# A change to a kernel

A Trainium2 kernel in raw Bass. Each change is traced through the code before it is run; then its result is given, and at the end why.

## The inputs

From the reference program:

~~~python
kernel_name = 'mk_macaron_d4_jaxref_r8_1ab274'
~~~

The reference program's inputs, by name, type and shape:

~~~text
L0_attn_x: float32 [1, 2048, 128]
L0_attn_w_qkv: float32 [128, 384]
L0_attn_w_out: float32 [128, 128]
L0_attn_pos_bias: float32 [44, 16]
L0_attn_scale_embed: float32 [44, 8]
L0_attn_if_gain: float32 [16]
L0_ffn_w_gate: float32 [352, 128]
L0_ffn_w_up: float32 [352, 128]
L0_ffn_w_down: float32 [128, 352]
L1_attn_wq: float32 [128, 128]
L1_attn_bq: float32 [128]
L1_attn_wk: float32 [128, 128]
L1_attn_bk: float32 [128]
L1_attn_wv: float32 [128, 128]
L1_attn_bv: float32 [128]
L1_attn_wo: float32 [128, 128]
L1_attn_bo: float32 [128]
L1_ffn_wqkv: float32 [2, 128, 1536]
L1_ffn_q_scale: float32 [2, 64]
L1_ffn_k_scale: float32 [2, 64]
L1_ffn_wo: float32 [2, 512, 128]
L1_ffn_ln_g: float32 [2, 128]
L1_ffn_ln_b: float32 [2, 128]
L1_ffn_w1: float32 [2, 128, 682]
L1_ffn_b1: float32 [2, 682]
L1_ffn_w2: float32 [2, 341, 128]
L1_ffn_b2: float32 [2, 128]
L2_attn_Wq: float32 [128, 128]
L2_attn_bq: float32 [128]
L2_attn_Wk: float32 [128, 128]
L2_attn_bk: float32 [128]
L2_attn_Wv: float32 [128, 128]
L2_attn_bv: float32 [128]
L2_attn_Wo: float32 [128, 128]
L2_attn_bo: float32 [128]
L2_ffn_w_router: float32 [8, 128]
L2_ffn_w1: float32 [128, 2048]
L2_ffn_w2: float32 [2048, 128]
L3_attn_Wq: float32 [128, 128]
L3_attn_bq: float32 [128]
L3_attn_Wk: float32 [128, 128]
L3_attn_bk: float32 [128]
L3_attn_Wv: float32 [128, 128]
L3_attn_bv: float32 [128]
L3_attn_Wp: float32 [128, 128]
L3_attn_bp: float32 [128]
L3_attn_rel_bias_table: float32 [32, 16]
L3_ffn_Wr: float32 [128, 8]
L3_ffn_br: float32 [8]
L3_ffn_W1: float32 [8, 128, 512]
L3_ffn_b1: float32 [8, 512]
L3_ffn_W2: float32 [8, 512, 128]
L3_ffn_b2: float32 [8, 128]
~~~

## The kernel

This version passes the check below. Parts that the changes do not touch are left out, as marked.

~~~python
from contextlib import ExitStack
import numpy as np
import concourse.bass as bass
from concourse import mybir
ALU = mybir.AluOpType
ACT = mybir.ActivationFunctionType
AXX = mybir.AxisListType.X
F32 = mybir.dt.float32
BF16 = mybir.dt.bfloat16
I32 = mybir.dt.int32
N = 2048
NT = 16
OFFS = list(range(41)) + [128, 48, 192]
NJ = len(OFFS)
PAD = 192
NEG = -1.0e30
MAGIC = 1.5 * 2.0 ** 22
SPLIT = 2.0 ** 22 + 1.0
NSTAGE = 12
START = 0
ONES = float(np.frombuffer(np.array([0x3F803F80], np.uint32).tobytes(), np.float32)[0])
def const_arrays():
# ... lines 23 to 63 left out
    c["c_rot8"] = np.tile(np.stack([np.concatenate([co, co]), np.concatenate([-si, si])], 1), (16, 1, 1)).astype(f)
# ... lines 65 to 67 left out
    hot = np.zeros((32, 2, 384), f)
    neg = np.zeros((16, 2, 384), f)
# ... lines 70 to 79 left out
class Queue:
    def __init__(self, sem):
        self.sem, self.count, self.items, self.waited = sem, 0, [], {}
    def wait(self, *tokens):
        for t in tokens:
            if not t:
                continue
            if isinstance(t, list):
                self.wait(*t)
            elif self.waited.get(t[0].num, 0) < t[1]:
                self.waited[t[0].num] = t[1]
                self.items.append(lambda e, t=t: e.wait_ge(t[0], t[1]))
    def do(self, fn, *tokens):
        self.wait(*tokens)
        self.count += 1
        self.items.append(lambda e: fn(e).then_inc(self.sem, 1))
        return (self.sem, self.count)
    def now(self):
        return (self.sem, self.count) if self.count else None
    def tt(self, o, a, b, op, *w):
        return self.do(lambda e: e.tensor_tensor(o, a, b, op), *w)
    def ts(self, o, a, s1, s2, op0, op1, *w):
        if op1 is None:
            return self.do(lambda e: e.tensor_scalar(o, a, s1, None, op0), *w)
        return self.do(lambda e: e.tensor_scalar(o, a, s1, s2, op0, op1), *w)
    def stt(self, o, a, s, b, op0, op1, *w):
        return self.do(lambda e: e.scalar_tensor_tensor(o, a, s, b, op0, op1), *w)
    def red(self, o, a, op, *w, neg=None, mag=None):
        return self.do(lambda e: e.tensor_reduce(o, a, AXX, op, negate=neg, apply_absolute_value=mag), *w)
    def copy(self, o, a, *w):
        return self.do(lambda e: e.tensor_copy(o, a), *w)
    def act(self, o, a, f, *w, bias=0.0, scale=1.0, acc=None):
        return self.do(lambda e: e.activation(o, a, f, bias=bias, scale=scale, accum_out=acc), *w)
    def fill(self, o, v, *w):
        return self.do(lambda e: e.memset(o, v), *w)
    def recip(self, o, a, *w):
        return self.do(lambda e: e.reciprocal(o, a), *w)
    def mm(self, parts, *w):
        def fn(e):
            for o, l, r, a, z in parts:
                last = e.matmul(o, l, r, start=a, stop=z, skip_group_check=True)
            return last
        return self.do(fn, *w)
    def tr(self, parts, ident, *w):
        def fn(e):
            for o, a in parts:
                k = a.shape[0]
                last = e.transpose(o, a, ident[0:k, 0:k])
            return last
        return self.do(fn, *w)
class DmaSem:
    def __init__(self, sem):
        self.sem, self.count = sem, 0
    def load(self, q, o, a, *w):
        q.wait(*w)
        self.count += 16
        q.items.append(lambda e: e.dma_start(o, a).then_inc(self.sem, 16))
        return (self.sem, self.count)
class Arena:
    def __init__(self, t, size):
        self.t, self.size, self.at = t, size, 0
    def f32(self, *shape, parts=128):
        n = int(np.prod(shape))
        a = self.t[0:parts, self.at:self.at + n]
        self.at += n + (n & 1)
        assert self.at <= self.size, ("arena", self.at, self.size)
        return shaped(a, shape)
    def bf16(self, *shape, parts=128):
        n = int(np.prod(shape))
        m = (n + 1) // 2
        a = self.t[0:parts, self.at:self.at + m].bitcast(BF16)
        self.at += m + (m & 1)
        assert self.at <= self.size, ("arena", self.at, self.size)
        return shaped(a[:, 0:n], shape)
def shaped(a, shape):
    if len(shape) == 1:
        return a
    names = "abcd"[:len(shape)]
    return a.rearrange("p (%s) -> p %s" % (" ".join(names), " ".join(names)),
                       **{x: s for x, s in zip(names[1:], shape[1:])})
def bc(a, shape, *at):
    for x in at:
        a = a.unsqueeze(x)
    return a.broadcast_to(list(shape))
class Prog:
    pass
def build(nc, I, out, scr, stop=NSTAGE):
    ctx = ExitStack()
    with ctx:
        def sb(name, n):
            return ctx.enter_context(nc.sbuf_tensor(name, [128, n], F32))
        def sem(name):
            return ctx.enter_context(nc.semaphore(name))
        g = Prog()
        g.I, g.scr = I, scr
        g.X = shaped(sb("X", 2048)[:, :], (NT, 128))
        g.XN = shaped(sb("XN", 2048)[:, :], (NT, 128))
        g.XT = sb("XT", 2052)
        g.C = sb("C", 128 * 4 + 16 + 128)
        g.identb = ctx.enter_context(nc.sbuf_tensor("identb", [128, 128], BF16))
# ... lines 180 to 185 left out
        ps = ctx.enter_context(nc.psum_tensor("ps", [128, 4096], F32))
        g.ps = ps
        g.bank = [ps[:, 512 * b:512 * b + 512] for b in range(8)]
        g.free = [None] * 8
        V, A, G, P, S = (Queue(sem(n)) for n in ("s_dve", "s_act", "s_pool", "s_pe", "s_sp"))
        g.V, g.A, g.G, g.P, g.S = V, A, G, P, S
        g.l0_ready = False
        g.d_x, g.d_c, g.d_w, g.d_out, g.d_scr, g.d_w2 = (
            DmaSem(sem(n)) for n in ("d_x", "d_c", "d_w", "d_out", "d_scr", "d_w2"))
        g.d_st = [DmaSem(sem("d_st%d" % i)) for i in range(2)]
        g.d_ms = [DmaSem(sem("d_ms%d" % i)) for i in range(4)]
        g.d_ps = [DmaSem(sem("d_ps%d" % i)) for i in range(4)]
        g.d_h, g.d_r, g.d_b = (DmaSem(sem(n)) for n in ("d_h", "d_r", "d_b"))
# ... lines 199 to 213 left out
        t = g.d_out.load(S, out, g.X, g.V.now(), g.A.now(), g.G.now())
        S.wait(t, *[(d.sem, d.count) for d in [g.d_scr] + g.d_ps])
        block = ctx.enter_context(nc.Block())
        @block.vector
        def _(e):
            for f in V.items:
                f(e)
        @block.scalar
        def _(e):
            for f in A.items:
                f(e)
        @block.gpsimd
        def _(e):
            for f in G.items:
                f(e)
        @block.tensor
        def _(e):
            for f in P.items:
                f(e)
        @block.sync
        def _(e):
            for f in S.items:
                f(e)
        assert max(q.count for q in (V, A, G, P, S)) < 60000
def barrier(g):
    tokens = [q.now() for q in (g.V, g.A, g.G, g.P)]
    for q in (g.V, g.A, g.G, g.P, g.S):
        q.wait(*tokens)
    g.free = [None] * 8
def normalize(g, src, dst, *w):
    V, G = g.V, g.G
    ready = {}
    out = []
    def statistics(c):
        tiles = range(4 * c, 4 * c + 4)
        ts = [V.do(lambda e, i=i: e.bn_stats(g.st[:, i, :], src[:, i, :]), *w) for i in tiles]
        for i, t in zip(tiles, ts):
            t = V.do(lambda e, i=i: e.bn_aggr(g.mv[:, i, :], g.st[:, i, :]), t)
        cols = slice(4 * c, 4 * c + 4)
        t = V.ts(g.rs[:, cols], g.mv[:, cols, 1], 1e-5, None, ALU.add, None, t)
        ready[c] = G.tt(g.rs[:, cols], g.rs[:, cols], g.half[:, cols], ALU.pow, t, g.t_half)
    def apply(c):
        for i in range(4 * c, 4 * c + 4):
            out.append(V.ts(dst[:, i, :], src[:, i, :], g.mv[:, i, 0:1], g.rs[:, i:i + 1], ALU.subtract, ALU.mult,
                            ready[c]))
# ... lines 259 to 264 left out
def turn(g, src, dst, ready, scale=None, bias=None, shifted=False, banks=(0, 1)):
    A, V, P = g.A, g.V, g.P
# ... lines 267 to 271 left out
        cols = slice(512 * c, 512 * c + 512)
# ... lines 273 to 284 left out
def quant(g, dst, src, ng, m, *w):
    V, G = g.V, g.G
# ... lines 287 to 290 left out
    t1 = V.ts(r, s, (1.0 / 6.0) * (1.0 + 2.0 ** -22), 1e-12, ALU.mult, ALU.max, t)
# ... lines 292 to 294 left out
    t2 = V.stt(b, a, SPLIT, a, ALU.mult, ALU.subtract, t)
    t3 = g.A.act(c, a, ACT.Abs, t)
    t3 = V.ts(ai, c, 1.0, None, ALU.is_lt, None, t3)
    t2 = V.stt(b, a, SPLIT, b, ALU.mult, ALU.subtract, t2)
# ... lines 299 to 301 left out
def l0_ffn(g):
    V, A, G, P, S = g.V, g.A, g.G, g.P, g.S
    ar = g.ar
    if not g.l0_ready:
        g.l0_ready = True
        g.wr.at = 0
        g.wgu = g.wr.f32(704)
        g.wdt = g.wr.f32(3, 128)
        W = ar.f32(1120)
# ... lines 311 to 329 left out
        ar.at = 0
    H = ar.f32(2, 4, 352)
    SG = ar.f32(2, 352)
    HT = ar.f32(2, 3, 512)
# ... lines 334 to 338 left out
        mm = [z[:, 0:32] for z in m[0]]
        t = quant(g, x4, x4, 32, mm, tn[4 * c:4 * c + 4], V.now())
        tx += [t] * 4
    tT = turn(g, g.XN, g.XT, tx)
# ... lines 343 to 368 left out
        parts = []
# ... lines 370 to 383 left out
def l0_attn(g):
    V, A, G, P, S = g.V, g.A, g.G, g.P, g.S
    ar = g.ar
    I = g.I
    W = ar.f32(512)
# ... lines 389 to 395 left out
    QT = ar.f32(2048)
    KT = ar.f32(PAD + 2048)
    VT = ar.f32(PAD + 2048)
    NPR, LS, LT = 12, 4, 8
    PR = ar.f32(7, 512)
    PV = ar.f32(8, 512)
    PR = [PR[:, i, :] for i in range(7)] + [g.XN[:, 4 * i:4 * i + 4, :].rearrange("p a b -> p (a b)") for i in range(4)]
    PV = [PV[:, i, :] for i in range(8)] + [g.XT[:, 512 * i:512 * i + 512] for i in range(4)]
    S8 = ar.f32(6, 512)
    SM = ar.f32(4, NJ, 16)
    mx = ar.f32(4, 16)
    sm = ar.f32(4, 16)
    EP = ar.bf16(4, NJ, 3, 16)
    ET = ar.bf16(2, NJ // 2, 512, parts=96)
    YT = ar.f32(512)
# ... lines 411 to 416 left out
    tw = g.d_w.load(S, sel32, I["c_sel"])
# ... lines 418 to 427 left out
    tT = turn(g, g.XN, g.XT, tn)
# ... lines 429 to 437 left out
    g.free[2] = g.free[3] = [g.free[2], g.free[3]]
# ... lines 439 to 444 left out
        def product(j):
            s = f["npr"] % 11
            f["npr"] += 1
            q = G if s % 4 == 3 else V
            o = PAD + 512 * c - OFFS[j]
            made[j] = s, q.tt(PR[s], QT[:, 512 * c:512 * c + 512], KT[:, o:o + 512], ALU.mult,
                              tq[:c + 1], tk, prf[s])
        def gather(j, first, last):
            gr, b = j // 8, j // 8 % 2
            s, t = made[j]
            p = 32 * ((j % 8) // 2)
            prf[s] = P.mm([(g.bank[b][p:p + 32, :], W2[:, j, :], PR[s], j % 2 == 0, j % 2 == 1)],
                          t, g.free[b] if first else None, tW)
            if last:
                n = 128 if gr < 5 else 64
                g.free[b] = A.act(S8[0:n, gr, :], g.bank[b][0:n, :], ACT.Copy, prf[s], s8f[gr])
                ts8[c, gr] = g.free[b]
# ... lines 462 to 475 left out
        def lift(k):
            v = g.ps[:, 1024:1024 + 704]
            parts = [(v[:, 128 * gr:min(704, 128 * gr + 128)],
                      S8[0:128 if gr < 5 else 64, gr, 128 * k:128 * k + 128]) for gr in range(6)]
            t = P.tr(parts, g.ident, [ts8[c, gr] for gr in range(6)], g.free[2])
            for gr in range(6):
                s8f[gr] = t
            t = V.tt(SM[:, k, :, :].rearrange(flat), v, posb.rearrange(flat), ALU.add, t, f["sm"], tw)
            g.free[2] = t
            if c == 0 and k < 2:
                t = V.tt(SM[:, k, :, :], SM[:, k, :, :], bc(lmask[:, k, :], [128, NJ, 16], 2), ALU.add, t)
            tkn[k] = V.red(mx[:, k, :], SM[:, k, :, :].rearrange("p j h -> p h j"), ALU.max, t)
        def expo(k):
            t = V.tt(SM[:, k, :, :], SM[:, k, :, :], bc(mx[:, k, :], [128, NJ, 16], 1), ALU.subtract, tkn[k])
            tkn[k] = A.act(SM[:, k, :, :], SM[:, k, :, :], ACT.Exp, t)
        def norm(k):
            t = V.red(sm[:, k, :], SM[:, k, :, :].rearrange("p j h -> p h j"), ALU.add, tkn[k])
            t = V.recip(sm[:, k, :], sm[:, k, :], t)
            t = V.tt(sm[:, k, :], sm[:, k, :], gain, ALU.mult, t)
            t = V.tt(SM[:, k, :, :], SM[:, k, :, :], bc(sm[:, k, :], [128, NJ, 16], 1), ALU.mult, t)
            tkn[k] = A.act(EP[:, k, :, 0, :], SM[:, k, :, :], ACT.Copy, t, f["ep"])
        def split(k):
            t = G.tt(SM[:, k, :, :], SM[:, k, :, :], EP[:, k, :, 0, :], ALU.subtract, tkn[k])
            t1 = A.act(EP[:, k, :, 1, :], SM[:, k, :, :], ACT.Copy, t)
            tkn[k] = G.tt(EP[:, k, :, 2, :], SM[:, k, :, :], EP[:, k, :, 1, :], ALU.subtract, t, t1)
        def drop(n):
            v = g.bank[4].bitcast(BF16)[0:96, 0:512]
            t = P.tr([(v[:, 128 * k:128 * k + 128], EP[:, k, 2 * n:2 * n + 2, :, :].rearrange("p a b c -> p (a b c)"))
                      for k in range(4)], g.identb, [tkn[k] for k in range(4)], g.free[4])
            g.free[4] = tet[c, n] = A.act(ET[:, c % 2, n, :], v, ACT.Copy, t, etf[c % 2])
            if n == 21:
                f["sm"] = [tkn[k] for k in range(4)]
                f["ep"] = t
# ... lines 509 to 535 left out
        def through(j):
            s = j % NPR
            pvf[s - 1] = P.mm([(g.bank[7], W[:, 384:512], PV[s - 1], j == 1, j == NJ - 1)], pair[j],
                              g.free[7] if j == 1 else None)
        def close():
            t = A.act(YT, g.bank[7], ACT.Copy, pvf[(NJ - 1) % NPR - 1], f["yt"])
            g.free[7] = t
            f["yt"] = P.tr([(g.bank[4][:, 128 * k:128 * k + 128], YT[:, 128 * k:128 * k + 128]) for k in range(4)],
                           g.ident, t, g.free[4])
            xs = g.X[:, 4 * c:4 * c + 4, :].rearrange("p a b -> p (a b)")
            g.free[4] = V.tt(xs, g.bank[4], xs, ALU.add, f["yt"])
# ... lines 547 to 557 left out
def weave(*lists):
    order = sorted((a + (b - a) * (i + 0.5) / len(x), k, i) for k, (x, a, b) in enumerate(lists) for i in range(len(x)))
    for _, k, i in order:
        lists[k][0][i]()
def l1_ffn(g):
    V, A, G, P, S = g.V, g.A, g.G, g.P, g.S
    ar = g.ar
    I = g.I
    tn = normalize(g, g.X, g.XN)
    rot = ar.f32(NT, 256)
    tr_ = g.d_r.load(S, rot, I["c_rot"])
    band = ar.bf16(2, 192)
    b32 = ar.f32(2, 192)
    tb = g.d_b.load(S, b32, I["c_band"])
    tband = V.copy(band, b32, tb)
    mark = ar.at
    XF = g.XN
    tx = tn
    for l in range(2):
        ar.at = mark
        g.wr.at = 0
        WQ = g.wr.f32(1536)
        WO = g.wr.f32(4, 128)
# ... lines 581 to 583 left out
        LG = g.wr.f32(2)
        B2 = g.wr.f32(128)
        QS = g.wr.f32(4, 64)
# ... lines 587 to 593 left out
        g.d_w2.load(S, B2, I["h_b2"][l])
        tw = g.d_w2.load(S, QS, I["h_qs"][l])
        KTA = ar.f32(4, 64 + 2048)
        rq = ar.f32(NT, 256)
        QK = ar.f32(3, 1024)
        T2 = ar.f32(1024)
        SQ = ar.f32(1024)
        QT = ar.f32(3, 4, 128)
        VS = ar.f32(7, 512)
        VP = ar.f32(8, 512, parts=64)
# ... lines 604 to 606 left out
        PB = ar.f32(3, 8, 192)
        PT = ar.f32(2, 8, 128)
        PTP = ar.f32(2, 8, 128, parts=64)
        OT = ar.f32(2, 4, 128)
        trq = V.tt(rq.rearrange("p i (a b) -> p i a b", a=4), rot.rearrange("p i (a b) -> p i a b", a=4),
                   bc(QS, [128, NT, 4, 64], 1), ALU.mult, tr_, tw)
        tz = [V.fill(g.XT[64:128, 0:1], 0.0), G.fill(KTA[:, :, 0:64], 0.0), G.fill(VP[:, 7, :], 0.0)]
        tT = turn(g, XF, g.XT, tx, shifted=True)
        nbk = [0]
        def bank():
            b = 4 + nbk[0] % 4
            nbk[0] += 1
            return b
        vfree, vpfree, qkfree, qtfree = [None] * 7, [None] * 8, [None] * 3, [None] * 3
        rnfree, nbfree, pbfree, ptfree, otfree = [None] * 4, [None] * 2, [None] * 3, [None] * 2, [None] * 2
        last = {"t2": None, "sq": None, "s": None}
        qkr, tkt, tqt, trn, te, tp, tv, tpt, tot, tnb, tpr = ({} for _ in range(11))
        def proj(i, j):
            b = bank()
            t = P.mm([(g.bank[b], g.XT[:, 128 * i:128 * i + 128], WQ[:, 512 * j:512 * j + 512], True, True)],
                     g.free[b], tT[i // 4], tT[max(0, i * 128 - 1) // 512], tz, tw)
            if j < 2:
                sq = A.act(SQ[:, 512 * j:512 * j + 512], g.bank[b], ACT.Square, t, last["sq"])
                tpr[i, j] = b, t, sq
            else:
                tv1 = A.act(VS[:, i % 7, :], g.bank[b], ACT.Copy, t, vfree[i % 7])
                tv2 = V.copy(VP[:, i % 8, :], g.bank[b][64:128, :], tv1, vpfree[i % 8], tz)
                g.free[b] = tv[i] = [tv1, tv2]
        def proj_q(i):
            proj(i, 0)
        def proj_k(i):
            proj(i, 1)
        def proj_v(i):
            proj(i, 2)
        def rotate(i):
# ... lines 642 to 644 left out
            for j in range(2):
                b, t, sq = tpr[i, j]
                src = g.bank[b].rearrange("p (h d) -> p h d", h=8)
                o1 = QK[:, q2, 512 * j:512 * j + 512].rearrange("p (h d) -> p h d", h=8)
                o2 = T2[:, 512 * j:512 * j + 512].rearrange("p (h d) -> p h d", h=8)
                V.tt(o1, src, bc(r4[:, 2 * j, :], [128, 8, 64], 1), ALU.mult, t, sq, trq, qkfree[q2])
                V.tt(o2[:, :, 0:32], src[:, :, 32:64], bc(r4[:, 2 * j + 1, 0:32], [128, 8, 32], 1), ALU.mult, last["t2"])
                t = V.tt(o2[:, :, 32:64], src[:, :, 0:32], bc(r4[:, 2 * j + 1, 32:64], [128, 8, 32], 1), ALU.mult)
                g.free[b] = [t, sq]
                ta.append(t)
            tr = V.red(rn[:, r, :], SQ.rearrange("p (a b) -> p a b", b=64), ALU.add, tpr[i, 0][2], tpr[i, 1][2],
                       rnfree[r])
            last["sq"] = tr
            t1 = G.tt(QK[:, q2, :], QK[:, q2, :], T2, ALU.add, ta)
            last["t2"] = t1
            t = G.tt(rn[:, r, :], rn[:, r, :], g.half[:, :], ALU.pow, tr)
            t = G.ts(rn[:, r, :], rn[:, r, :], 1e12, None, ALU.min, None, t)
            ko = QK[:, q2, 512:1024].rearrange("p (h d) -> p h d", h=8)
            t2 = G.tt(ko, ko, bc(rn[:, r, 8:16], [128, 8, 64], 2), ALU.mult, t, t1)
            trn[i] = G.ts(rn[:, r, 0:8], rn[:, r, 0:8], 8.0, None, ALU.mult, None, t)
            qkr[i] = [t1, t2]
        def turn_q(i):
            b = bank()
            t = P.tr([(g.bank[b][:, 128 * k:128 * k + 128], QK[:, i % 3, 128 * k:128 * k + 128]) for k in range(4)],
                     g.ident, g.free[b], qkr[i])
            qkfree[i % 3] = t
            g.free[b] = tqt[i] = A.act(QT[:, i % 3, :, :].rearrange("p a b -> p (a b)"), g.bank[b], ACT.Copy, t,
                                       qtfree[i % 3])
        def turn_k(i):
            b = bank()
            t = P.tr([(g.bank[b][:, 128 * k:128 * k + 128], QK[:, i % 3, 512 + 128 * k:640 + 128 * k]) for k in range(4)],
                     g.ident, g.free[b], qkr[i])
            qkfree[i % 3] = t
            g.free[b] = tkt[i] = A.act(KTA[:, :, 64 + 128 * i:192 + 128 * i],
                                       g.bank[b].rearrange("p (a b) -> p a b", a=4), ACT.Copy, t)
        def place():
            return {h: g.bank[2 * (h % 2) + h // 4][:, 192 * (h // 2 % 2):192 * (h // 2 % 2) + 192] for h in range(8)}
        def scores(i):
# ... lines 683 to 694 left out
            for o in range(2):
                t = V.red(nv[:, o], v[:, 2 * o:2 * o + 2], ALU.max, t, nbfree[i % 2], neg=True)
            t = V.tt(nb[:, i % 2, :], nb[:, i % 2, :], rn[:, i % 4, 0:8], ALU.mult, t, trn[i])
            tnb[i] = t
        def exps(i, heads):
            where = place()
            for h in heads:
                te[i] = A.act(PB[:, i % 3, h, :], where[h], ACT.Exp,
                              tnb[i], pbfree[i % 3], scale=rn[:, i % 4, h:h + 1], bias=nb[:, i % 2, h:h + 1],
                              acc=rs[:, i % 3, h:h + 1])
            last["s"] = nbfree[i % 2] = rnfree[i % 4] = te[i]
        def exps0(i):
            exps(i, (0, 1, 2))
        def exps1(i):
            exps(i, (3, 4, 5))
        def exps2(i):
            exps(i, (6, 7))
        def divide(i):
            t = V.recip(rs[:, i % 3, :], rs[:, i % 3, :], te[i])
            tp[i] = V.tt(PB[:, i % 3, :, :], PB[:, i % 3, :, :], bc(rs[:, i % 3, :], [128, 8, 192], 2), ALU.mult, t)
        def turn_weights(i, k):
# ... lines 716 to 718 left out
            g.free[b] = A.act(PT[:, i % 2, 4 * k:4 * k + 4, :].rearrange("p a b -> p (a b)"), g.bank[b],
                              ACT.Copy, t, ptfree[i % 2])
            tpt.setdefault(i, []).append(g.free[b])
            b = bank()
# ... lines 723 to 728 left out
        def turn_weights0(i):
            turn_weights(i, 0)
        def turn_weights1(i):
            turn_weights(i, 1)
        def values(i):
# ... lines 734 to 744 left out
            ptfree[i % 2] = vfree[i % 7] = vpfree[vp] = t
            g.free[b] = tot[i] = A.act(OT[:, i % 2, :, :].rearrange("p a b -> p (a b)"), g.bank[b], ACT.Copy, t,
                                       otfree[i % 2])
        def outward(i):
            b = bank()
            t = P.mm([(g.bank[b][:, 0:128], OT[:, i % 2, k, :], WO[:, k, :], k == 0, k == 3) for k in range(4)],
                     tot[i], g.free[b])
            otfree[i % 2] = t
            g.free[b] = V.tt(XF[:, i, :], g.bank[b][:, 0:128], XF[:, i, :], ALU.add, t, tT)
            return g.free[b]
        order = ((proj_q, 0), (proj_k, 0), (rotate, 0), (scores, 3), (proj_v, 0), (divide, 4), (turn_k, 2),
# ... lines 756 to 762 left out
        ar.at = mark
        H2 = ar.f32(NT, 128)
        GS = ar.f32(2, 512)
        HT = ar.f32(3, 2048)
        t1 = G.copy(H2[:, :, 0:64], XF[:, :, 0:64])
        h2 = []
        for k in range(2):
# ... lines 770 to 776 left out
            t = P.mm(parts)
            g.free[k] = A.act(H2[:, a:a + 8, 64:128], o, ACT.Copy, t)
            h2.append(g.free[k])
        ti = normalize(g, H2, H2, h2, t1)
        tb2 = G.tt(XF, XF, bc(B2, [128, NT, 128], 1), ALU.add, h2, t1)
        tT = turn(g, H2, g.XT, ti, scale=LG[:, 0:1], bias=LG[:, 1:2])
        gf = [None, None]
        n = 0
        th = {}
        for c in range(4):
            th[c] = []
            for m in range(3):
                r = min(128, 341 - 128 * m)
                b = 2 + 2 * (n % 2)
                rh = g.XT[:, 512 * c:512 * c + 512]
                t1 = P.mm([(g.bank[b + 1][0:r, :], W1[:, 341 + 128 * m:341 + 128 * m + r], rh, True, True)], tT[c], g.free[b + 1])
                t0 = P.mm([(g.bank[b][0:r, :], W1[:, 128 * m:128 * m + r], rh, True, True)], g.free[b])
                t1 = A.act(GS[0:r, n % 2, :], g.bank[b + 1][0:r, :], ACT.Gelu, t1, gf[n % 2], bias=B1[0:r, 3 + m:4 + m])
                g.free[b + 1] = t1
                t = V.stt(HT[0:r, m, 512 * c:512 * c + 512], g.bank[b][0:r, :], B1[0:r, m:m + 1], GS[0:r, n % 2, :],
                          ALU.add, ALU.mult, t0, t1)
                g.free[b] = gf[n % 2] = t
                th[c].append(t)
# ... lines 800 to 811 left out
        tx = [None] * 16
    V.stt(g.X, XF, 0.5, g.X, ALU.mult, ALU.add)
def attn8(g, pre, names, scale, causal):
    V, A, G, P, S = g.V, g.A, g.G, g.P, g.S
    ar = g.ar
    I = g.I
    W = ar.f32(6 if causal else 4, 128)
    bqk = ar.f32(4 if causal else 2)
    bvb = ar.f32(2, 128)
    for k in range(len(names)):
        g.d_w.load(S, W[:, k, :], I[pre + names[k]])
    g.d_w.load(S, bqk, I[pre + "bqk"])
    tw = g.d_w.load(S, bvb, I[pre + "bvo"])
    SK = ar.bf16(2, 2, 4, 2048)
    VV = ar.f32(NT, 16, 9)
    AO = g.XN
    MX = ar.f32(2, 4, 4, 4)
    MN = ar.f32(2, 16)
    MR = ar.f32(2, 16)
    MP = ar.bf16(2, 3, 16)
    MT = ar.bf16(2, 512)
    OT = ar.f32(2, 512)
    RD = ar.f32(2, 4, 4)
    thb = None
    if causal:
        HBB = ar.bf16(4, 16, 256)
        antib = ar.bf16(128)
        V.copy(antib, g.anti)
    mark = ar.at
    ring = 3 if causal else 4
    F = ar.f32(ring, 512)
    R = ar.f32(ring, 512)
    CP = ar.bf16(ring, 3, 512)
    if causal:
        F2 = ar.f32(ring, 512)
        HB = ar.f32(16, 256)
        g.wr.at = 0
        ROT = g.wr.f32(2, 2048)
        trot = g.d_r.load(S, ROT, I["c_rot8"])
    tn = normalize(g, g.X, g.XN)
    tT = turn(g, g.XN, g.XT, tn)
    tones = []
    for s in range(2):
        for kind, v in ((1, ONES), (0, 0.0)):
            tones.append(G.fill(SK[64:67, s, kind, :, :].rearrange("p a b -> p (a b)").bitcast(F32), v, G.now()))
    ff = [None] * ring
    tscr = []
    for c in range(4):
        for k in range(2):
            b = 2 + k
            n = (2 * c + k) % ring
            t = P.mm([(g.bank[b], W[:, k, :], g.XT[:, 512 * c:512 * c + 512], True, True)], g.free[b], tT[c], tw)
            t = A.act(F[:, n, :], g.bank[b], ACT.Identity, t, ff[n], bias=bqk[:, k:k + 1])
            g.free[b] = t
            if causal:
                t2 = P.mm([(g.bank[b + 4], W[:, 4 + k, :], g.XT[:, 512 * c:512 * c + 512], True, True)],
                          g.free[b + 4])
                t2 = A.act(F2[:, n, :], g.bank[b + 4], ACT.Identity, t2, ff[n], bias=bqk[:, 2 + k:3 + k])
                g.free[b + 4] = t2
                t = V.tt(F[:, n, :], F[:, n, :], ROT[:, 0, 512 * c:512 * c + 512], ALU.mult, t, trot)
                t2 = V.tt(F2[:, n, :], F2[:, n, :], ROT[:, 1, 512 * c:512 * c + 512], ALU.mult, t2)
                t = V.tt(F[:, n, :], F[:, n, :], F2[:, n, :], ALU.add, t, t2)
            t1 = A.act(CP[:, n, 0, :], F[:, n, :], ACT.Copy, t)
            t = V.tt(R[:, n, :], F[:, n, :], CP[:, n, 0, :], ALU.subtract, t1)
            t2 = A.act(CP[:, n, 1, :], R[:, n, :], ACT.Copy, t)
            t = V.tt(CP[:, n, 2, :], R[:, n, :], CP[:, n, 1, :], ALU.subtract, t2)
            ff[n] = g.d_ps[n].load(S, g.scr["parts"][k, :, :, 512 * c:512 * c + 512].rearrange("a p t -> p a t"),
                                 CP[:, n, :, :], t)
            tscr.append(ff[n])
    tall = tscr[-ring:]
    tov = G.fill(VV[:, :, :, 8:9], 1.0, G.now())
    tvv = []
    def project_v(i):
        b = 4 + i % 2
        t = P.mm([(g.bank[b][:, 0:128], g.XT[:, 128 * i:128 * i + 128], W[:, 2, :], True, True)], g.free[b], tT[i // 4])
        g.free[b] = V.tt(VV[:, i, :, 0:8], g.bank[b][:, 0:128].rearrange("p (h d) -> p h d", h=16),
                         bvb[:, 0, :].rearrange("p (h d) -> p h d", h=16), ALU.add, t, tw)
        tvv.append(g.free[b])
    if causal:
        xn = g.XN.rearrange("p a b -> p (a b)")
        hot, neg, tab = xn[0:32, 0:768], xn[0:16, 768:1536], xn[0:32, 1536:1552]
        g.d_b.load(S, hot, I["c_hot"], tT)
        g.d_b.load(S, neg, I["c_neg"])
        t = g.d_b.load(S, tab, I["L3_attn_rel_bias_table"])
        t0 = P.mm([(g.bank[6][0:16, 0:384], tab, hot[:, 0:384], True, True)], t, g.free[6])
        t1 = P.mm([(g.bank[7][0:16, 0:384], tab, hot[:, 384:768], True, True)], g.free[7])
        t0 = V.tt(neg[:, 0:384], neg[:, 0:384], g.bank[6][0:16, 0:384], ALU.add, t0)
        t1 = V.tt(neg[:, 384:768], neg[:, 384:768], g.bank[7][0:16, 0:384], ALU.add, t1)
        g.free[6], g.free[7] = t0, t1
        t = g.d_scr.load(S, g.scr["bias"], neg, t0, t1)
        S.wait(t)
        src = g.scr["bias"]
        t = None
        for v in (1, 0):
            for h in range(16):
                ap = bass.AP(src.tensor, src.offset + h * 768 + v * 384, [[1, 128], [1, 256]])
                tl = g.d_h.load(S, HB[:, h, :], ap, t)
            t = thb = A.act(HBB[:, 3 * (1 - v), :, :], HB, ACT.Copy, tl)
            if v:
                t = V.tt(HB, HB, HBB[:, 0, :, :], ALU.subtract, t)
                t = A.act(HBB[:, 1, :, :], HB, ACT.Copy, t)
                t = V.tt(HBB[:, 2, :, :], HB, HBB[:, 1, :, :], ALU.subtract, t)
        thb = [t, thb]
    PAIRS = [(0, 0), (0, 1), (1, 0), (1, 1), (0, 2), (2, 0), (1, 2), (2, 1), (2, 2)]
    tload = {}
    skf = [None, None]
    def load(gr):
        s = gr % 2
        S.wait(*tall, skf[s])
        S.wait(tones[2 * s + 1])
        for kind in range(2):
            for n, pr in enumerate(PAIRS):
                row = 8 * n if n < 8 else 67
                src = g.scr["parts"][kind, pr[kind], 32 * gr:32 * gr + 32, :].rearrange("(h d) t -> d h t", d=8)
                t = g.d_st[s].load(S, SK[row:row + 8, s, kind, :, :], src)
        tload[gr] = [t, tones[2 * s + 1]] if gr < 2 else [
            t, G.fill(SK[64:67, s, 0, :, :].rearrange("p a b -> p (a b)").bitcast(F32), 0.0, skf[s], G.now())]
    PB = HB.rearrange("p a b -> p (a b)").rearrange("p (a b) -> p a b", a=4) if causal else ar.f32(4, 1024)
    load(0)
    for i in range(NT):
        project_v(i)
    load(1)
    mxf, mpf, otf = [None] * 2, [None] * 2, [None] * 2
    pbf = [thb] * 4
    r1 = [0]
    npb = [0]
    tm = {}
    tpv = {}
    stages = [(gr, qc) for gr in range(4) for qc in range(4)]
    def max_parts(n, st):
        qc = stages[n][1]
        i = 4 * qc + st % 4
        keys = 128 * (i + 1) if causal else N
        return [(n, st, kc) for kc in range((keys + 511) // 512)]
    def max_step(n, st, kc):
        gr, qc = stages[n]
        s = gr % 2
        h, i = st // 4, 4 * qc + st % 4
        keys = 128 * (i + 1) if causal else N
        w = min(512, keys - 512 * kc)
        b = 5 + r1[0] % 3
        r1[0] += 1
        near = []
        if causal:
            lo, hi = max(128 * (i - 1), 512 * kc), min(128 * (i + 1), 512 * kc + w)
            if hi > lo:
                near = [(g.bank[b][:, lo - 512 * kc:hi - 512 * kc], antib,
                         HBB[:, 3, 4 * gr + h, lo - 128 * (i - 1):hi - 128 * (i - 1)], False, True)]
        parts = [(g.bank[b][:, 0:w], SK[0:75, s, 0, h, 128 * i:128 * i + 128],
                  SK[0:75, s, 1, h, 512 * kc:512 * kc + w], True, not near)]
        t = P.mm(parts + near, g.free[b], tload[gr], thb)
        g.free[b] = V.red(MX[:, n % 2, h, st % 4, kc:kc + 1], g.bank[b][:, 0:w], ALU.max, t, mxf[n % 2])
    def max_rows(n):
# ... lines 965 to 967 left out
        last = V.now()
        if causal:
            nk = qc + 1
        else:
            nk = 4
        mv = MX[:, q, :, :, 0:nk].rearrange("p h i k -> p (h i) k")
        t = V.red(MN[:, q, :], mv, ALU.max, last, neg=True)
        mxf[q] = t
        t = V.copy(MP[:, q, 0, :], MN[:, q, :], t, mpf[q])
        t = V.tt(MR[:, q, :], MN[:, q, :], MP[:, q, 0, :], ALU.subtract, t)
        t = V.copy(MP[:, q, 1, :], MR[:, q, :], t)
        t = V.tt(MP[:, q, 2, :], MR[:, q, :], MP[:, q, 1, :], ALU.subtract, t)
        b = 5 + r1[0] % 3
        r1[0] += 1
# ... lines 982 to 986 left out
        g.free[b] = t
# ... lines 988 to 991 left out
    O = 4
    def exp_step(n, kt, us):
        gr, qc = stages[n]
        s = gr % 2
        lo = 0
        if causal:
            if kt > 4 * qc + 3:
                return
            lo = max(0, 128 * (kt - 4 * qc))
        w = 512 - lo
        for u in us:
            b = 2 * u
            ts = []
            for k in range(2):
                h = 2 * u + k
                o = g.bank[b + k][:, lo:512]
                near = []
                if causal:
                    a, z = max(128 * kt, 512 * qc), min(128 * kt + 256, 512 * qc + 512)
                    if z > a:
                        near = [(g.bank[b + k][:, a - 512 * qc:z - 512 * qc], antib,
                                 HBB[:, m, 4 * gr + h, a - 128 * kt:z - 128 * kt], False, m == 2)
                                for m in range(3)]
                ts.append(P.mm([(o, SK[0:75, s, 1, h, 128 * kt:128 * kt + 128],
                                 SK[0:75, s, 0, h, 512 * qc + lo:512 * qc + 512], True, not near)] + near,
                               g.free[b + k], tm[n], tload[gr], thb))
            x = npb[0] % 4
            npb[0] += 1
            src = g.ps[:, 512 * b:512 * b + 1024].rearrange("p (a b) -> p a b", a=2)[:, :, lo:512]
            dst = PB[:, x, :].rearrange("p (a b) -> p a b", a=2)[:, :, lo:512]
            te = A.act(dst, src, ACT.Exp, ts, pbf[x], scale=scale)
            g.free[b] = g.free[b + 1] = te
            pend.append((n, kt, u, x, te, lo))
    pend = []
    def pv():
        n, kt, u, x, te, lo = pend.pop(0)
        gr, qc = stages[n]
        last = (4 * qc + 3) if causal else NT - 1
        parts = []
        for k in range(2):
            h = 2 * u + k
            parts.append((g.bank[O][32 * h:32 * h + 9, lo:512], VV[:, kt, 4 * gr + h, :],
                          PB[:, x, 512 * k + lo:512 * k + 512], kt == 0, kt == last))
        t = P.mm(parts, te, g.free[O] if kt == 0 else None, tvv, tov)
# ... lines 1036 to 1044 left out
        g.free[O] = t
# ... lines 1046 to 1058 left out
    g.free[O] = V.now()
    steps = [(n, kt, u) for n in range(16) for kt in range(4 * stages[n][1] + 4 if causal else 16) for u in range(2)]
    ahead = []
    at = 0.0
    for n in range(16):
        size = 2.0 * (4 * stages[n][1] + 4 if causal else 16)
        items = [x for st in range(16) for x in max_parts(n, st)]
        ahead += [(at + size * (k + 1) / len(items), max_step, x) for k, x in enumerate(items)]
# ... lines 1067 to 1069 left out
    def run_ahead(to):
        nonlocal done
        while done < len(ahead) and ahead[done][0] <= to:
            ahead[done][1](*ahead[done][2])
            done += 1
    def lead(j):
        return min(40, 9 + 2.75 * j if causal else 33 + j / 4)
    run_ahead(lead(0))
    for j, x in enumerate(steps):
# ... lines 1079 to 1085 left out
    tao = [V.now()] * NT
    tb = G.tt(g.X, g.X, bc(bvb[:, 1, :], [128, NT, 128], 1), ALU.add, tw, G.now())
    tT = turn(g, AO, g.XT, tao)
    for c in range(4):
        b = 2 + c % 2
        t = P.mm([(g.bank[b][:, 128 * k:128 * k + 128], g.XT[:, 512 * c + 128 * k:512 * c + 128 * k + 128], W[:, 3, :],
                   True, True) for k in range(4)], tT[c], g.free[b])
        xs = g.X[:, 4 * c:4 * c + 4, :].rearrange("p a b -> p (a b)")
        g.free[b] = V.tt(xs, g.bank[b], xs, ALU.add, t, tb)
def l1_attn(g):
    attn8(g, "L1a_", ("wq", "wk", "wv", "wo"), 0.25, False)
def l3_attn(g):
    attn8(g, "L3a_", ("wq", "wk", "wv", "wo", "wqr", "wkr"), 8.0 ** -0.5, True)
def l2_attn(g):
    V, A, G, P, S = g.V, g.A, g.G, g.P, g.S
    ar = g.ar
    I = g.I
    W = ar.f32(4, 128)
# ... lines 1104 to 1109 left out
    g.d_w.load(S, bb, I["L2a_bb"])
    tw = g.d_w.load(S, sc, I["c_sc"])
    QT = ar.f32(2048)
    KV = ar.f32(2, 256)
    VO = ar.f32(NT, 130)
    KS = ar.f32(NT, 2, 128)
    R4 = ar.f32(2, 144)
    T1 = ar.f32(2, 144)
    T3 = ar.f32(2, 144)
    tn = normalize(g, g.X, g.XN)
    tT = turn(g, g.XN, g.XT, tn)
    to = G.fill(VO[:, :, 128:130], 1.0)
    tq = []
    for c in range(4):
        b = 2 + c % 2
        t = P.mm([(g.bank[b], W[:, 0, :], g.XT[:, 512 * c:512 * c + 512], True, True)], tT[c], g.free[b], tw)
        g.free[b] = A.act(QT[:, 512 * c:512 * c + 512], g.bank[b], ACT.Relu, t, bias=bq[:, 0:1])
        tq.append(g.free[b])
    kvf = [None, None]
    tk = []
    for i in range(NT):
        b = 4 + i % 2
        t = P.mm([(g.bank[b][:, 0:256], g.XT[:, 128 * i:128 * i + 128],
                   W[:, 1:3, :].rearrange("p a b -> p (a b)"), True, True)], g.free[b], tT[i // 4])
        t1 = V.tt(KV[:, i % 2, 0:128], g.bank[b][:, 0:128], bb[:, 0, :], ALU.add, t, kvf[i % 2])
        t2 = V.tt(VO[:, i, 0:128], g.bank[b][:, 128:256], bb[:, 1, :], ALU.add)
        g.free[b] = t2
        for k in range(2):
            t = V.ts(KS[:, i, k, :], KV[:, i % 2, 0:128], 0.0, sc[:, i, k:k + 1], ALU.max, ALU.mult, t1)
        kvf[i % 2] = t
        tk += [t, t2]
    for k in range(2):
        t = P.mm([(g.bank[6 + k][:, 0:129], KS[:, i, k, :], VO[:, i, 0:129], i == 0, i == NT - 1) for i in range(NT)],
                 g.free[6 + k], tk, to)
        V.tt(R4[:, k, 0:128], g.bank[6 + k][:, 0:128], g.blk8, ALU.mult, t)
        g.free[6 + k] = tr4 = V.ts(R4[:, k, 128:144], g.blk, g.bank[6 + k][:, 128:129], None, ALU.mult, None)
    tf = [None, None]
    tao = []
    for i in range(NT):
        b = 2 + i % 2
        q = i % 2
        t = P.mm([(g.bank[b][:, 0:288], QT[:, 128 * i:128 * i + 128], R4.rearrange("p a b -> p (a b)"), True, True)],
                 g.free[b], tq, tr4)
        t = V.ts(T1[:, q, :], g.bank[b][:, 0:144], sc[:, i, 0:1], None, ALU.mult, None, t, tf[q])
        t = V.stt(T3[:, q, :], g.bank[b][:, 144:288], sc[:, i, 1:2], T1[:, q, :], ALU.mult, ALU.add, t)
        g.free[b] = t
        t = V.ts(T3[:, q, 128:144], T3[:, q, 128:144], 1e-4, None, ALU.max, None, t)
        t = V.recip(T3[:, q, 128:144], T3[:, q, 128:144], t)
        t = V.tt(g.XN[:, i, :].rearrange("p (h d) -> p h d", h=16), T3[:, q, 0:128].rearrange("p (h d) -> p h d", h=16),
                 bc(T3[:, q, 128:144], [128, 16, 8], 2), ALU.mult, t, tT)
        tf[q] = t
        tao.append(t)
    tb = G.tt(g.X, g.X, bc(bb[:, 2, :], [128, NT, 128], 1), ALU.add, tn, tw)
    g.P.wait(tk)
    tT = turn(g, g.XN, g.XT, tao)
    for c in range(4):
        b = 4 + c % 2
        t = P.mm([(g.bank[b][:, 128 * k:128 * k + 128], g.XT[:, 512 * c + 128 * k:512 * c + 128 * k + 128], W[:, 3, :],
                   True, True) for k in range(4)], tT[c], g.free[b])
        xs = g.X[:, 4 * c:4 * c + 4, :].rearrange("p a b -> p (a b)")
        g.free[b] = V.tt(xs, g.bank[b], xs, ALU.add, t, tb)
def moe(g, nf, top2):
    V, A, G, P, S = g.V, g.A, g.G, g.P, g.S
    ar = g.ar
    I = g.I
# ... lines 1175 to 1177 left out
    WR = ar.f32(8)
    BR = ar.f32(8)
    LT = ar.f32(2, 8, 8)
    g.d_w.load(S, WR, I[pre + "wr"])
    g.d_w.load(S, BR, I[pre + "br"]) if not top2 else None
    tw = g.d_w.load(S, LT, I["c_lt"])
    if not top2:
        B1 = ar.f32(8, nf)
        B2 = ar.f32(128, parts=8)
        GT = ar.f32(2048, parts=8)
        g.d_w.load(S, B1, I[pre + "b1"])
        tw = g.d_w.load(S, B2, I[pre + "b2"])
    for e in range(8):
        g.d_w2.load(S, W1[:, e, :], I[pre + "w1"][:, e, :])
        tw2 = g.d_w2.load(S, W2[:, e, :, :], I[pre + "w2"][:, e, :, :])
    HT = ar.f32(nf, 2048)
    L = ar.f32(NT, 8)
    L2 = ar.f32(NT, 8)
    m = ar.f32(NT)
    BE = ar.f32(NT, 64)
    TM = ar.f32(NT, 64)
    tn = normalize(g, g.X, g.XN)
    tT = turn(g, g.XN, g.XT, tn)
    t = P.mm([(g.bank[2][:, 8 * i:8 * i + 8], g.XT[:, 128 * i:128 * i + 128], WR, True, True) for i in range(NT)],
             tT, tw, g.free[2])
    lg = g.bank[2][:, 0:128].rearrange("p (i e) -> p i e", e=8)
    if top2:
        t = V.copy(L, lg, t)
    else:
        t = V.tt(L, lg, bc(BR, [128, NT, 8], 1), ALU.add, t, tw)
    g.free[2] = t
    s8, s88 = [128, NT, 8], [128, NT, 8, 8]
# ... lines 1210 to 1221 left out
        t2 = V.tt(tm[:, i], pj[:, i], pe[:, i], ALU.is_equal)
# ... lines 1223 to 1235 left out
        t2 = V.red(BE[:, :, 0:8], TM.rearrange("p i (e j) -> p i e j", e=8), ALU.add, t2, t)
# ... lines 1237 to 1281 left out
    parts = []
# ... lines 1283 to 1293 left out
    g.free[b] = txs[4 * c + 3]
def l2_ffn(g):
    moe(g, 2, True)
def l3_ffn(g):
    moe(g, 4, False)
def lay_out(x):
# ... lines 1300 to 1307 left out
    o["h_se"] = np.ascontiguousarray(np.tile(a["L0_attn_scale_embed"].T, (16, 1)))
# ... lines 1309 to 1322 left out
    for pre, src, names, tr in (("L1a_", "L1_attn_", ("wq", "wk", "wv", "wo"), True),
                                ("L3a_", "L3_attn_", ("Wq", "Wk", "Wv", "Wp"), False),
                                ("L2a_", "L2_attn_", ("Wq", "Wk", "Wv", "Wo"), True)):
# ... lines 1326 to 1351 left out
def program(nc, arrays, stop=NSTAGE):
    named, I = {}, {}
    for name, v in arrays.items():
        named["in_" + name] = v
        I[name] = nc.dram_tensor("in_" + name, v.shape, mybir.dt.from_np(v.dtype), kind="ExternalInput").ap()
    out = nc.dram_tensor("out_0", (128, NT, 128), F32, kind="ExternalOutput").ap()
    scr = {"parts": nc.dram_tensor("scr_parts", (2, 3, 128, 2048), BF16, kind="Internal").ap(),
           "bias": nc.dram_tensor("scr_bias", (16, 768), F32, kind="Internal").ap()}
    build(nc, I, out, scr, stop)
    return named
def kernel(**inputs):
    import concourse.bacc as _bacc
    from concourse.bass_utils import run_bass_kernel_spmd as _run
    nc = _bacc.Bacc("TRN2", target_bir_lowering=False, num_devices=1)
    named = program(nc, lay_out(inputs))
    r = _run(nc, [named], core_ids=[0])
    got = r.results[0]["out_0"]
    return np.ascontiguousarray(got.transpose(1, 0, 2)).reshape(1, N, 128)
~~~

## The check

Each version is built for the chip and then run in the instruction-level simulator with its race detector on. The run must end, and the outputs must be finite and agree with the reference within bounds. A version can fail by a data race, a semaphore race, a deadlock, NaN or inf, wrong values, a read of memory that it has not written, or a refusal by the build. The simulator fills memory that was never written with NaN and refuses most reads of bytes that still belong to an earlier tile.

## Change 1, to the kernel above

~~~diff
--- before.py
+++ after.py
@@ -854,30 +854,75 @@
     for s in range(2):
         for kind, v in ((1, ONES), (0, 0.0)):
             tones.append(G.fill(SK[64:67, s, kind, :, :].rearrange("p a b -> p (a b)").bitcast(F32), v, G.now()))
+    if causal:
+        xn = VV.rearrange("p a b c -> p (a b c)")
+        hot, neg, tab = xn[0:32, 0:768], xn[0:16, 768:1536], xn[0:32, 1536:1552]
+        g.d_b.load(S, hot, I["c_hot"])
+        g.d_b.load(S, neg, I["c_neg"])
+        t = g.d_b.load(S, tab, I["L3_attn_rel_bias_table"])
+        t0 = P.mm([(g.bank[6][0:16, 0:384], tab, hot[:, 0:384], True, True)], t, g.free[6])
+        t1 = P.mm([(g.bank[7][0:16, 0:384], tab, hot[:, 384:768], True, True)], g.free[7])
+        t0 = V.tt(neg[:, 0:384], neg[:, 0:384], g.bank[6][0:16, 0:384], ALU.add, t0)
+        t1 = V.tt(neg[:, 384:768], neg[:, 384:768], g.bank[7][0:16, 0:384], ALU.add, t1)
+        g.free[6], g.free[7] = t0, t1
+        t = g.d_scr.load(S, g.scr["bias"], neg, t0, t1)
+        S.wait(t)
+        tneg = t
+        src = g.scr["bias"]
+        def load_bias(v, t):
+            for h in range(16):
+                ap = bass.AP(src.tensor, src.offset + h * 768 + v * 384, [[1, 128], [1, 256]])
+                tl = g.d_h.load(S, HB[:, h, :], ap, t)
+            return tl
+        tl = load_bias(1, None)
     ff = [None] * ring
     tscr = []
-    for c in range(4):
-        for k in range(2):
-            b = 2 + k
-            n = (2 * c + k) % ring
-            t = P.mm([(g.bank[b], W[:, k, :], g.XT[:, 512 * c:512 * c + 512], True, True)], g.free[b], tT[c], tw)
-            t = A.act(F[:, n, :], g.bank[b], ACT.Identity, t, ff[n], bias=bqk[:, k:k + 1])
-            g.free[b] = t
-            if causal:
-                t2 = P.mm([(g.bank[b + 4], W[:, 4 + k, :], g.XT[:, 512 * c:512 * c + 512], True, True)],
-                          g.free[b + 4])
-                t2 = A.act(F2[:, n, :], g.bank[b + 4], ACT.Identity, t2, ff[n], bias=bqk[:, 2 + k:3 + k])
-                g.free[b + 4] = t2
-                t = V.tt(F[:, n, :], F[:, n, :], ROT[:, 0, 512 * c:512 * c + 512], ALU.mult, t, trot)
-                t2 = V.tt(F2[:, n, :], F2[:, n, :], ROT[:, 1, 512 * c:512 * c + 512], ALU.mult, t2)
-                t = V.tt(F[:, n, :], F[:, n, :], F2[:, n, :], ALU.add, t, t2)
-            t1 = A.act(CP[:, n, 0, :], F[:, n, :], ACT.Copy, t)
-            t = V.tt(R[:, n, :], F[:, n, :], CP[:, n, 0, :], ALU.subtract, t1)
-            t2 = A.act(CP[:, n, 1, :], R[:, n, :], ACT.Copy, t)
-            t = V.tt(CP[:, n, 2, :], R[:, n, :], CP[:, n, 1, :], ALU.subtract, t2)
-            ff[n] = g.d_ps[n].load(S, g.scr["parts"][k, :, :, 512 * c:512 * c + 512].rearrange("a p t -> p a t"),
-                                 CP[:, n, :, :], t)
-            tscr.append(ff[n])
+    tf = {}
+    def project(m):
+        c, k = divmod(m, 2)
+        b, n = 2 + k, m % ring
+        cols = slice(512 * c, 512 * c + 512)
+        t = P.mm([(g.bank[b], W[:, k, :], g.XT[:, cols], True, True)], g.free[b], tT[c], tw)
+        t = A.act(F[:, n, :], g.bank[b], ACT.Identity, t, ff[n], bias=bqk[:, k:k + 1])
+        g.free[b] = t
+        if causal:
+            t2 = P.mm([(g.bank[b + 2], W[:, 4 + k, :], g.XT[:, cols], True, True)], g.free[b + 2])
+            t2 = A.act(F2[:, n, :], g.bank[b + 2], ACT.Identity, t2, ff[n], bias=bqk[:, 2 + k:3 + k])
+            g.free[b + 2] = t2
+            t = V.tt(F[:, n, :], F[:, n, :], ROT[:, 0, cols], ALU.mult, t, trot)
+            t2 = G.tt(F2[:, n, :], F2[:, n, :], ROT[:, 1, cols], ALU.mult, t2, trot, tones[-1])
+            t = [t, t2]
+        tf[m] = t
+    def part(m):
+        c, k = divmod(m, 2)
+        n = m % ring
+        t = tf[m]
+        if causal:
+            t = V.tt(F[:, n, :], F[:, n, :], F2[:, n, :], ALU.add, t)
+        t1 = A.act(CP[:, n, 0, :], F[:, n, :], ACT.Copy, t)
+        t = V.tt(R[:, n, :], F[:, n, :], CP[:, n, 0, :], ALU.subtract, t1)
+        tf[m] = t
+    def part2(m):
+        c, k = divmod(m, 2)
+        n = m % ring
+        t = A.act(CP[:, n, 1, :], R[:, n, :], ACT.Copy, tf[m])
+        t = V.tt(CP[:, n, 2, :], R[:, n, :], CP[:, n, 1, :], ALU.subtract, t)
+        ff[n] = g.d_ps[n].load(S, g.scr["parts"][k, :, :, 512 * c:512 * c + 512].rearrange("a p t -> p a t"),
+                               CP[:, n, :, :], t)
+        tscr.append(ff[n])
+    for m in range(10):
+        if m >= 2:
+            part2(m - 2)
+        if m < 8:
+            project(m)
+        if 1 <= m < 9:
+            part(m - 1)
+    if causal:
+        t = A.act(HBB[:, 0, :, :], HB, ACT.Copy, tl)
+        t = V.tt(HB, HB, HBB[:, 0, :, :], ALU.subtract, t)
+        t = A.act(HBB[:, 1, :, :], HB, ACT.Copy, t)
+        t = V.tt(HBB[:, 2, :, :], HB, HBB[:, 1, :, :], ALU.subtract, t)
+        thb = [t, A.act(HBB[:, 3, :, :], HB, ACT.Copy, load_bias(0, t))]
     tall = tscr[-ring:]
     tov = G.fill(VV[:, :, :, 8:9], 1.0, G.now())
     tvv = []
@@ -887,31 +932,6 @@
         g.free[b] = V.tt(VV[:, i, :, 0:8], g.bank[b][:, 0:128].rearrange("p (h d) -> p h d", h=16),
                          bvb[:, 0, :].rearrange("p (h d) -> p h d", h=16), ALU.add, t, tw)
         tvv.append(g.free[b])
-    if causal:
-        xn = g.XN.rearrange("p a b -> p (a b)")
-        hot, neg, tab = xn[0:32, 0:768], xn[0:16, 768:1536], xn[0:32, 1536:1552]
-        g.d_b.load(S, hot, I["c_hot"], tT)
-        g.d_b.load(S, neg, I["c_neg"])
-        t = g.d_b.load(S, tab, I["L3_attn_rel_bias_table"])
-        t0 = P.mm([(g.bank[6][0:16, 0:384], tab, hot[:, 0:384], True, True)], t, g.free[6])
-        t1 = P.mm([(g.bank[7][0:16, 0:384], tab, hot[:, 384:768], True, True)], g.free[7])
-        t0 = V.tt(neg[:, 0:384], neg[:, 0:384], g.bank[6][0:16, 0:384], ALU.add, t0)
-        t1 = V.tt(neg[:, 384:768], neg[:, 384:768], g.bank[7][0:16, 0:384], ALU.add, t1)
-        g.free[6], g.free[7] = t0, t1
-        t = g.d_scr.load(S, g.scr["bias"], neg, t0, t1)
-        S.wait(t)
-        src = g.scr["bias"]
-        t = None
-        for v in (1, 0):
-            for h in range(16):
-                ap = bass.AP(src.tensor, src.offset + h * 768 + v * 384, [[1, 128], [1, 256]])
-                tl = g.d_h.load(S, HB[:, h, :], ap, t)
-            t = thb = A.act(HBB[:, 3 * (1 - v), :, :], HB, ACT.Copy, tl)
-            if v:
-                t = V.tt(HB, HB, HBB[:, 0, :, :], ALU.subtract, t)
-                t = A.act(HBB[:, 1, :, :], HB, ACT.Copy, t)
-                t = V.tt(HBB[:, 2, :, :], HB, HBB[:, 1, :, :], ALU.subtract, t)
-        thb = [t, thb]
     PAIRS = [(0, 0), (0, 1), (1, 0), (1, 1), (0, 2), (2, 0), (1, 2), (2, 1), (2, 2)]
     tload = {}
     skf = [None, None]
~~~

### Trace

1. The hunks, in order.
 - Hunk 1a, after the `tones` fills: the bias build moves up. `hot`, `neg`, `tab` now lie in `VV` instead of `g.XN`; the first `g.d_b` load loses its `tT` wait. It touches banks 6 and 7, `d_b`, `d_scr`, `d_h` and `HB`. `tneg` is new; `load_bias` is a closure.
 - Hunk 1b: the projection loop becomes `project`, `part`, `part2`, skewed over `range(10)`. The second matmul moves from `b + 4` to `b + 2`. The F2 product moves from V to G.
 - Hunk 1c: the HBB split runs after the pipeline; `thb` is a two-token list.
 - Hunk 2: the old bias block, after `project_v`, is removed.

2. Shapes in `VV`. `VV = ar.f32(NT, 16, 9)` has 2304 words per partition. The rearrangement covers `hot` 0..767, `neg` 768..1535 and `tab` 1536..1551, all within 2304. Start partitions are 0, as before. `VV` has no earlier reader or writer in this stage. The removed `tT` guarded transposes out of `g.XN`; `VV` is an arena range and not part of `g.XN`, so that wait has no object left. What precedes the stage is in omitted lines of `build`; the arena's first buffer, `W`, is DMA-loaded under the same conditions.

3. Does P read the three loads only when landed? They total 48 on `d_b`. The matmul `t0` waits on the last token, the full sum, so partial completions cannot satisfy it. The Trainium skill's page on DMA says only the full count means landed data, and this wait asks for it. `neg` is read by V after `t0`, which itself followed that wait. Both matmuls write different banks, at [0:16, 0:384], fp32.

4. Can the Pool fill overwrite `neg` while the DMA to `scr["bias"]` still reads it? `tneg` is never waited on by name, and `tov = G.fill(VV[:, :, :, 8:9], 1.0, G.now())` writes column 8, 17, ..., including words inside 768..1535. Follow the chain:
 - S executes `S.wait(t)` on `d_scr`, so every later S item is issued after the read finished.
 - The `d_ps[0]` DMA of `part2(0)` is a later S item; its completion is `ff[0]`.
 - `project(3)` has n = 0; its `A.act(F[:, 0, :], ..., t, ff[n])` waits for it.
 - The F2 activation follows on A, and the G product waits on its token `t2`.
 - `G.fill` waits on `G.now()`, whose count includes the products of m = 3..7.
 The read therefore finishes before the fill through semaphores alone.

5. The other VV accesses. `hot` and `tab` are read by P's `t0`/`t1`; the F2 activation waits on a later P count, G waits on that activation, and the fill follows. V's accesses to `neg` precede the `d_scr` DMA, which waits on `t0, t1`. The `project_v` V writes wait on P matmuls that wait on bank 4 or 5's A token from late projections (m = 6 and 7), themselves after `ff` tokens. That covers the same DMA. All bytes of `VV` are rewritten: columns 0:8 by V and column 8 by G, before use through `tvv, tov`.

6. The pipeline by hand, causal, ring 3.
 - m = 0: `project(0)`. m = 1: `project(1)`, `part(0)`. m = 2: `part2(0)`, `project(2)`, `part(1)`.
 - m = 3: `part2(1)`, `project(3)` in slot 0; `ff[0]` already exists.
 - m = 7: `part2(5)`, `project(7)` in slot 1, `ff[1]` from m = 4, set at trip 6.
 - m = 8: `part2(6)`, `part(7)`. m = 9: `part2(7)`.
 Is `tf[m]` replaced too early? It is set by `project`, consumed and replaced by `part`, then consumed by `part2`, in that order for each m. With ring 4, `project(4)` needs `ff[0]`, set at trip 2.

7. Slot reuse. `ff[0]` follows `part2(0)`'s V write of `CP[:, 0, 2, :]`, which waits on the A copy reading R. The earlier V write of R[0] is waited on by that copy, and itself follows the copy of F and the sum reading F2. So refilling F[0] and F2[0] after `ff[0]` covers their readers, the G product included, since `part` waits on `[t, t2]`. R[0] and CP[0] are rewritten only downstream of that refill. A and V run different slots between, so the skew creates no shared bytes.

8. The G product. `G.tt(F2..., ROT[:, 1, cols], ..., t2, trot, tones[-1])` is a `mult` with SBUF operands only, all fp32, so Pool may take them; the skill's GPSIMD page forbids PSUM. ROT is waited for by both G and V. In-place F2 is elementwise on the same partitions. The port contention with VectorE costs time only.

9. Banks. k = 0 uses 2 and 4; k = 1 uses 3 and 5. Each new matmul waits on `g.free` of its own bank, and the A reader updates it. Banks 6 and 7 keep `t0`, `t1` as free tokens for `max_step`. `project_v` inherits `g.free[4]` and `g.free[5]`. `turn` defaults to banks 0 and 1; its body is left out. The P matmul without `tT` follows one on the same queue that waited on it.

10. HB and HBB. `load_bias(1, None)` comes after the `S.wait`, so DRAM `scr["bias"]` has landed. A waits on the sixteenth token, a total of 256 new increments. The split then alternates A, V, A, V, each waiting on the previous; the final V token passes to `load_bias(0, t)`, so HB is refilled only after both its A reads and its V reads. `src` in the closure is bound before the call and is not rebound in printed `attn8` scope. The last `A.act` waits on the second batch. PB aliases HB and `pbf = [thb] * 4` carries both tokens. P waits on `thb` before reading HBB; its V token also follows `V.copy(antib, g.anti)`.

11. Could the new order hang? S holds d_b, d_scr, the first HB batch, eight `d_ps` stores, then the second batch, which waits on V. Every token used by a queue was created by an item already appended, and no wait points forward in construction order. No cycle forms. `d_h`'s second batch cannot add to the first wait, since it starts after A passed it. `tall = tscr[-ring:]` holds m = 5, 6, 7, covering slots 2, 0, 1 at their final counts.

12. Weighing. Values are the same arithmetic with a commuted schedule, and no changed line leaves bytes unwritten. The riskiest access is the fill of `VV` over `neg` with `tneg` unused; it is closed by `S.wait(t)` ahead of the `d_ps` stores and the `ff[n]` wait in `project`. The omitted lines carry the remaining doubt. The forecast is that the version passes.

Verdict before the run: it passes the check (chance of passing: 88 in 100).

### Result

The version passed the check.

## Why change 1 passed

A near version failed with a data race:

~~~text
RaceCondition: Serialization hazard (Pool instruction with Q7 core 0 writing SBUF partitions 64-79 then Pool instruction with Q7 core 4 writing SBUF partitions 64-79): the earlier instruction is Pool instruction #570 and engine Pool is only synchronized with Pool instructions through #569 when the current instruction issues; two Q7 cores both reading, or both writing, the same 16 SBUF partitions at the same time can corrupt data and hang the Pool engine (seen on trn2 hardware). Make the Pool engine wait for the earlier instruction's completion before it issues the current one.
Earlier instruction:
[cut]
~~~

From that version to this one:

~~~diff
--- before.py
+++ after.py
@@ -891,5 +891,5 @@
             g.free[b + 2] = t2
             t = V.tt(F[:, n, :], F[:, n, :], ROT[:, 0, cols], ALU.mult, t, trot)
-            t2 = G.tt(F2[:, n, :], F2[:, n, :], ROT[:, 1, cols], ALU.mult, t2, trot)
+            t2 = G.tt(F2[:, n, :], F2[:, n, :], ROT[:, 1, cols], ALU.mult, t2, trot, tones[-1])
             t = [t, t2]
         tf[m] = t
~~~

The easiest place to break was the first Pool product after the `tones` fills. Each fill writes `SK[64:67, ...]`, an operand that starts at partition 64, so Q7 core 0 serves partitions 64-79. `G.tt(F2[:, n, :], ...)` starts at partition 0, so core 4 serves partitions 64-79. The bytes differ, yet both cores write the same 16 SBUF partitions, and program order on Pool does not hold one core back for another.

The fills are chained by `G.now()`, so a wait on the last one, `tones[-1]`, covers all four. The near version waits only on `t2` (a ScalarE token) and `trot`; neither follows the last fill. Its message fits: core 0 then core 4 on 64-79, with Pool synchronized through #569 but not #570. The instruction listing is cut, but the last fill itself waits on the third, which fits #569 and #570, and the one added wait, on that last fill, removes the race; the product of m = 0 is the next Pool instruction after it.

The deciding rule, two cores both writing the same partitions, comes from the message. The Trainium skill's GPSIMD page supports its basis: consecutive Pool instructions are no barrier between cores. Before the change this product ran on V, and the next printed Pool instruction in `attn8`, the `tov` fill, waited on `G.now()`. Later products start at partition 0 as well, so each core keeps its own 16 partitions.

On a chip. No chip run of this version is shown, and a pass in the simulator leaves that open.

The trace in hindsight. The forecast was right, but the decisive risk was never tested. Step 8 quoted `tones[-1]` but checked only whether Pool may take the operands, that ROT is waited for, that F2 is updated in place and who shares the port; it did not ask what the previous Pool instruction was or where its operand started. Step 12 therefore ranked the `VV` fill over `neg` as riskiest. Steps 4, 5, 7, 9, 10 and 11 do close the `VV` overlay, slot reuse, banks, `HB` refill and queue order; recounts of 48, 256 and the ring slots hold. The pass settles in the simulator the doubt step 12 left on omitted lines, among them `turn` from step 9.

To carry over. When an elementwise operation moves to Pool, compare the start partition of its operands with that of the preceding Pool instructions: different starts can give the same 16 partitions to different Q7 cores, and where both cores read them or both write them, a wait on the earlier Pool instruction's completion or an explicit drain is needed even if the bytes are disjoint.
